# A change to a kernel

A Trainium2 kernel in raw Bass. Each change is traced through the code before it is run; then its result is given, and at the end why.

## The inputs

The reference program's inputs, by name, type and shape:

~~~text
x: float32 [4, 1024, 256]
ctx_1024: float32 [4, 64, 256]
g_xattn: float32 [2]
g_ffn: float32 [2]
L0_xattn_Wq: float32 [256, 256]
L0_xattn_Wk: float32 [256, 256]
L0_xattn_Wv: float32 [256, 256]
L0_xattn_Wo: float32 [256, 256]
L0_xattn_bo: float32 [256]
L0_ffn_routing_token: float32 [256]
L0_ffn_gamma_light: float32 [256]
L0_ffn_w1_light: float32 [256, 128]
L0_ffn_b1_light: float32 [128]
L0_ffn_w2_light: float32 [128, 256]
L0_ffn_b2_light: float32 [256]
L0_ffn_gamma_heavy: float32 [256]
L0_ffn_w1_heavy: float32 [256, 1024]
L0_ffn_b1_heavy: float32 [1024]
L0_ffn_w2_heavy: float32 [1024, 256]
L0_ffn_b2_heavy: float32 [256]
L1_xattn_Wq: float32 [256, 256]
L1_xattn_bq: float32 [256]
L1_xattn_Wk: float32 [256, 256]
L1_xattn_bk: float32 [256]
L1_xattn_Wv: float32 [256, 256]
L1_xattn_bv: float32 [256]
L1_xattn_Wo: float32 [256, 256]
L1_xattn_bo: float32 [256]
L1_ffn_weight: float32 [256, 256]
L1_ffn_bias: float32 [256]
L1_ffn_so_conv_w: float32 [64, 4]
L1_ffn_so_conv_b: float32 [64]
L1_ffn_so_gamma: float32 [64]
L1_ffn_so_beta: float32 [64]
L1_ffn_so_lin_w: float32 [256, 64]
L1_ffn_so_lin_b: float32 [256]
L1_ffn_si_conv_w: float32 [64, 4]
L1_ffn_si_conv_b: float32 [64]
L1_ffn_si_gamma: float32 [64]
L1_ffn_si_beta: float32 [64]
L1_ffn_si_lin_w: float32 [256, 64]
L1_ffn_si_lin_b: float32 [256]
~~~

## The kernel

This version passes the check below. Parts that the changes do not touch are left out, as marked.

~~~python
import math
from contextlib import ExitStack
import concourse.bass as bass
from concourse import mybir
F32 = mybir.dt.float32
F32R = mybir.dt.float32r
BF16 = mybir.dt.bfloat16
U32 = mybir.dt.uint32
ALU = mybir.AluOpType
ACT = mybir.ActivationFunctionType
AX_X = mybir.AxisListType.X
ds = bass.ds
P = 128
BATCH, TOKENS, DIM = 4, 1024, 256
KEYS, HEADS, HEAD_DIM = 64, 16, 16
KH = DIM // P
# ... lines 17 to 32 left out
class Chain:
    def __init__(self, eng, sem):
        self.eng, self.sem, self.base, self.k, self.i, self.per = eng, sem, 0, 0, None, 0
    def did(self, ins):
        ins.then_inc(self.sem, 1)
        self.k += 1
        return ins
    def at(self):
        return self.base + self.k if self.i is None else self.i * self.per + (self.base + self.k)
    def settle(self):
        self.eng.wait_ge(self.sem, self.at())
    def enter(self, i, per):
        self.base, self.k, self.i, self.per = self.base + self.k, 0, i, per
    def leave(self, trips):
        assert self.k == self.per, (self.k, self.per)
        self.base, self.k, self.i = self.base + trips * self.per, 0, None
def build(nc, A):
    with ExitStack() as ctx:
# ... lines 51 to 70 left out
        ctxT = ctxT.rearrange("p (k b r n) -> p k b r n", k=KH, b=BATCH, r=2)
        kvqo, Wk, Wv, Wq, Wo = [], [], [], [], []
        for l in range(2):
            whole, views = parts(f"kvqo{l}", [KH * DIM] * 4)
            kvqo.append(whole)
            for w, v in zip((Wk, Wv, Wq, Wo), views):
                w.append(v.rearrange("p (k n) -> p k n", k=KH))
        light_w, (w1l, w2l) = parts("light_w", [KH * LIGHT, DIM])
        w1l = w1l.rearrange("p (k n) -> p k n", k=KH)
        heavy_w, (w1h, w2h) = parts("heavy_w", [KH * HEAVY, HEAVY // P * DIM])
        w1h, w2h = w1h.rearrange("p (k n) -> p k n", k=KH), w2h.rearrange("p (m n) -> p m n", m=HEAVY // P)
        gate_all, (conv_bd, gate_w, lin_bd) = parts("gate_all", [KH * P, KH * DIM, 2 * DIM])
        conv_bd, gate_w = (w.rearrange("p (k n) -> p k n", k=KH) for w in (conv_bd, gate_w))
        ones16 = sb("ones16", [P, P], BF16)
        gates = sb("gates", [P, 4])
        v_bias, bias1 = sb("v_bias", [P, DIM]), sb("bias1", [P, DIM])
        BO0, BO1, B2_LIGHT, B2_HEAVY, SO_B, SI_B = range(6)
        bias_gates = sb("bias_gates", [3, 1])
        bias3 = sb("bias3", [P, 6, DIM], BF16)
        arena = sb("arena", [P, 10496])
        def at(first, words, pattern=None, **sizes):
            flat = arena[:, first:first + words]
            return flat.rearrange(pattern, **sizes) if pattern else flat
        DEN, PROBS, YT, H, HT, K16, KT, VALL, Q16, VD = 0, 1024, 3072, 4096, 5120, 6144, 8192, 8704, 9728, 10240
        qT, q_low = ([sb(f"{n}{i}", [P, KH, CHUNK], F32R) for i in range(2)] for n in ("qT", "q_low"))
        inv_den = at(DEN, 1024, "p (m n) -> p m n", m=KH)
        probs = at(PROBS, 2048, "p (a n) -> p a n", a=4)
        yT = at(YT, 1024, "p (m n) -> p m n", m=KH)
        h = at(H, 1024, "p (t d) -> p t d", t=CHUNK_TILES)
        hT = at(HT, 1024, "p (m n) -> p m n", m=KH)
        k16 = at(K16, 2048).bitcast(BF16).rearrange("p (b m h k) -> p b m h k", b=BATCH, m=KH, h=8)
        kT = at(KT, 512, "p (m b k) -> p m b k", m=KH, b=BATCH)
        kT_low = sb("kT_low", [P, KH, BATCH, KEYS])
        v_all = at(VALL, 1024, "p (b d) -> p b d", b=BATCH)
        k_diag, k_diag_low = (sb(n, [P, KH, 8, KEYS], F32R) for n in ("k_diag", "k_diag_low"))
        q16 = at(Q16, 512).bitcast(BF16).rearrange("p (m n) -> p m n", m=KH)
        v_diag = at(VD, 256, "p (h d) -> p h d", h=HEADS)
        heavy_gT = at(PROBS, 2048, "p (m n) -> p m n", m=HEAVY // P)
        light_gT = at(YT, 512)
        bias_rows = at(YT, 256)[0:6, :]
        bias_piece = [at(YT + 256 + 128 * k, 128).bitcast(BF16)[0:6, :] for k in range(3)]
        larger16 = [at(DEN + i * 512, 512).bitcast(BF16) for i in range(4)]
        picked = [at(H + i * 514, 514, "p (j d) -> p j d", j=2) for i in range(2)]
        pickedT = at(Q16, 512, "p (k n) -> p k n", k=KH)
        heavy_y = [at(DEN + i * 512, 512, "p (j d) -> p j d", j=2) for i in range(2)]
        row_stats = sb("row_stats", [P, CHUNK_TILES, 6])
        mean_var = sb("mean_var", [P, CHUNK_TILES, 2])
        var_eps = sb("var_eps", [P, CHUNK_TILES])
        minus_half = sb("minus_half", [P, CHUNK_TILES])
        rstd = sb("rstd", [P, CHUNK_TILES])
        minus_mean = sb("minus_mean", [P, CHUNK_TILES])
        shift = sb("shift", [P, CHUNK_TILES])
        max16 = sb("max16", [P, CHUNK_TILES, HEADS], BF16)
        maxT16 = sb("maxT16", [P, CHUNK], BF16)
        token_row = sb("token_row", [P, DIM])
        ROW = DIM + 1
        normed = sb("normed", [P, TILES, ROW])
        big = sb("big", [P, BATCH * TOKENS])
        logit_rows = big[:, :].rearrange("p (b n) -> p b n", b=BATCH)
        heavy_rows = [big[:, i * 8 * DIM:(i + 1) * 8 * DIM].rearrange("p (t d) -> p t d", t=8) for i in range(2)]
        route_stats = sb("route_stats", [P, CHUNK_TILES, 6])
        route_mv = sb("route_mv", [P, CHUNK_TILES, 2])
        route_var = sb("route_var", [P, 6, CHUNK_TILES])
        row_scale = sb("row_scale", [P, CHUNK_TILES])
        row_norm = sb("row_norm", [P, TILES])
        raw_dot = sb("raw_dot", [P, CHUNK_TILES])
        dot_out = big[:, 0:DIM]
        logit = sb("logit", [P, TILES])
        level = sb("level", [P, BATCH])
        top_logit = sb("top_logit", [P, BATCH])
        minus_a = sb("minus_a", [P, BATCH])
        log_sum = sb("log_sum", [P, BATCH])
        args = sb("args", [P, TILES + BATCH])
        exps = sb("exps", [P, TILES + BATCH])
        capped = sb("capped", [P, TILES])
        part_sum = sb("part_sum", [P, BATCH])
        eighth = sb("eighth", [P, P])
        diag4 = sb("diag4", [4, BATCH])
        col4 = sb("col4", [4, 1])
        score_of = sb("score_of", [P, TILES])
        pick = at(HT + 512, 4 * TILES, "p (a n) -> p a n", a=4)
        flag16 = sb("flag16", [P, TILES], BF16)
        count16 = sb("count16", [P, BATCH], BF16)
        slot = sb("slot", [P, TILES], U32)
        pick_gate = sb("pick_gate", [P, 2])
# ... lines 156 to 161 left out
        rows2 = [at(first, 1024, "p (t d) -> p t d", t=CHUNK_TILES) for first in (H, PROBS)]
        rowsT2 = [at(first, 1024, "p (m n) -> p m n", m=KH) for first in (HT, DEN)]
        hs = [at(i * 256, 256) for i in range(2)]
        hsT = [at(512 + i * 256, 256, "p (k n) -> p k n", k=KH) for i in range(2)]
        acts = [at(1024 + i * 128, 128) for i in range(2)]
        work = [at(1280 + i * 512, 512) for i in range(2)]
        expw = [at(first, 512) for first in (2304, 4096)]
        taken = at(2816, 512)
        out_part = at(3328, 256)
        sparse = at(3584, 256)
        sparseT = at(3840, 256, "p (k n) -> p k n", k=KH)
        top8 = at(4608, 64, "p (r b n) -> p r b n", r=4, b=2)
# ... lines 174 to 177 left out
        bank = [ctx.enter_context(nc.psum_tensor(f"bank{i}", [P, 512], F32)) for i in range(8)]
        F0, F1, M0, M1, S0, S1, YB, DB = bank
        front = [F0, F1]
        mid = [M0, M1]
        score = [S0, S1]
        out_banks = [YB, DB]
# ... lines 184 to 215 left out
        picked_in, stored = sem("picked_in"), sem("stored")
        gathered = [sem(f"gathered{b}") for b in range(BATCH)]
        heavy_room = sem("heavy_room")
        heavy_T, heavy_Tsb, heavy_h, heavy_g, heavy_o, heavy_done, mixed = (
            sem(n) for n in ("heavy_T", "heavy_Tsb", "heavy_h", "heavy_g", "heavy_o", "heavy_done", "mixed"))
        S = [{n: sem(f"{n}_{l}") for n in names} for l in range(2)]
# ... lines 222 to 234 left out
        def _(sp):
# ... lines 236 to 249 left out
            def load_picked(b):
                sp.wait_ge(scattered[b], 16 * 8)
                if b >= 2:
                    sp.wait_ge(heavy_T, b - 1)
                    sp.wait_ge(heavy_done, b - 1)
                sp.dma_start(picked[b % 2][:, :, :], rows_in[b].rearrange("(j p) d -> p j d", p=P))\
                  .then_inc(picked_in, 16)
                sp.wait_ge(picked_in, 16 * (b + 1))
            def store_heavy(b):
                sp.wait_ge(heavy_done, b + 1)
                sp.dma_start(rows_out[b].rearrange("(j p) d -> p j d", p=P), heavy_y[b % 2][:, :, :])\
                  .then_inc(stored, 16)
                sp.wait_ge(stored, 16 * (b + 1))
                sp.sem_inc(heavy_room, 1)
            sp.sem_inc(heavy_room, 2)
# ... lines 265 to 275 left out
        def _(pool):
# ... lines 277 to 282 left out
            def row_rstd(s, n):
                pool.wait_ge(s["stats"], n)
                if not (isinstance(n, int) and n == 1):
                    pool.wait_ge(s["h_ready"], n - 1)
                plain(pool)
                step.did(pool.tensor_scalar(var_eps[:, :], mean_var[:, :, 1], LN_EPS, None, ALU.add))
                step.did(pool.tensor_scalar(minus_mean[:, :], mean_var[:, :, 0], -1.0, None, ALU.mult))
                step.settle()
                step.did(pool.tensor_tensor(rstd[:, :], var_eps[:, :], minus_half[:, :], ALU.pow))
                step.settle()
                pool.tensor_tensor(shift[:, :], minus_mean[:, :], rstd[:, :], ALU.mult).then_inc(s["rstd_ready"], 1)
# ... lines 294 to 299 left out
            def row_scales(c):
# ... lines 301 to 303 left out
                step.did(pool.tensor_scalar(v[0], route_mv[:, :, 1], LN_EPS, None, ALU.add))
# ... lines 305 to 309 left out
                step.did(pool.tensor_tensor(v[3], v[2], route_mv[:, :, 1], ALU.mult))
                step.settle()
                plain(pool)
                step.did(pool.tensor_scalar(v[4], v[3], (1e-12 / 16.0) ** 2, None, ALU.max))
                step.settle()
                step.did(pool.tensor_tensor(v[5], v[4], minus_half[:, :], ALU.pow))
                step.settle()
                pool.tensor_tensor(row_scale[:, :], v[5], v[1], ALU.mult).then_inc(scale_ready, 1)
                pool.tensor_tensor(row_norm[:, ds(c * 4, 4)], v[5], v[4], ALU.mult).then_inc(scale_ready, 1)
            def route_rows():
                for k in range(0, TILES, 2):
                    if k % 8 == 0:
                        pool.wait_ge(rows_sb, 2 * (k // 8) + 2)
                    if k >= 4:
                        pool.wait_ge(counted, k - 3)
                    pool.tensor_scalar(larger16[k % 4], logit_rows[:, k // 8, :], logit[:, k:k + 1], None,
                                       ALU.is_lt).then_inc(compared[0], 1)
                def clear(i):
                    step.did(pool.memset(heavy_rows[i][:, :, :], 0.0))
                for n in range(2):
                    pool.wait_ge(compared[n], TILES // 2)
                for i in range(2):
                    clear(i)
                step.settle()
                keys16(S[1], range(BATCH))
                pool.wait_ge(slot_ready, 1)
                for b in range(BATCH):
                    for t in range(8 * b, 8 * b + 8):
                        pool.indirect_dma_start(rows_in[b], bass.IndirectOffsetOnAxis(ap=slot[:, t:t + 1], axis=0),
                                                normed[:, t, :], None, bounds_check=ROUTED - 1,
                                                oob_is_err=False).then_inc(scattered[b], 16)
                def gather(b):
                    pool.wait_ge(stored, 16 * (b + 1))
                    for t in range(8 * b, 8 * b + 8):
                        pool.indirect_dma_start(heavy_rows[b % 2][:, t - 8 * b, :], None, rows_out[b],
                                                bass.IndirectOffsetOnAxis(ap=slot[:, t:t + 1], axis=0),
                                                bounds_check=ROUTED - 1, oob_is_err=False).then_inc(gathered[b], 16)
                def add_heavy(b):
                    pool.wait_ge(gathered[b], 16 * 8)
                    pool.tensor_tensor(x[:, 8 * b:8 * b + 8, :], x[:, 8 * b:8 * b + 8, :], heavy_rows[b % 2][:, :, :],
# ... lines 350 to 362 stand in the diff
            def gate_norm():
                pool.wait_ge(G["bn_done"], 1)
                pool.wait_ge(G["bias_added"], CHUNKS)
                c = [bn_tmp[:, i:i + 1] for i in range(5)]
                step.did(pool.tensor_scalar(c[0], bn_mv[:, 1:2], BN_EPS, None, ALU.add))
                step.settle()
                step.did(pool.tensor_tensor(c[1], c[0], minus_half[:, 0:1], ALU.pow))
                step.settle()
                step.did(pool.tensor_tensor(c[2], c[1], bn_cols[:, 1:2], ALU.mult))
                step.settle()
                step.did(pool.tensor_tensor(c[3], c[2], bn_mv[:, 0:1], ALU.mult))
                step.settle()
                pool.tensor_tensor(c[4], bn_cols[:, 2:3], c[3], ALU.subtract).then_inc(G["bn_ready"], 1)
            def gate_tile(t, e):
                pool.wait_ge(G["top_ready"], t + 1)
                pool.wait_ge(G["sparseT_ps"], t)
                pool.wait_ge(G["part_ready"], t)
                plain(pool)
                step.did(pool.tensor_scalar(taken, work[e], FOUND / 2, None, ALU.is_lt))
                step.settle()
                pool.tensor_tensor(taken, taken, expw[e], ALU.mult).then_inc(G["taken_ready"], 1)
                pool.wait_ge(G["taken_ready"], t + 1)
                pool.tensor_tensor(sparse, taken[:, DIM:], normed[:, ds(t, 1), 0:DIM].rearrange("p a d -> p (a d)"), ALU.mult).then_inc(G["sparse_ready"], 1)
                pool.wait_ge(G["part_ready"], t + 1)
                rows = x[:, ds(t, 1), :].rearrange("p a d -> p (a d)")
                pool.tensor_tensor(rows, rows, out_part, ALU.add).then_inc(G["part_added"], 1)
            def gate_scales(c):
                pool.wait_ge(G["stats"], c + 1)
                plain(pool)
                step.did(pool.tensor_scalar(route_var[:, 0, :], route_mv[:, :, 1], LN_EPS, None, ALU.add))
                step.settle()
                pool.tensor_tensor(row_scale[:, :], route_var[:, 0, :], minus_half[:, :], ALU.pow).then_inc(G["rstd_ready"], 1)
                pool.wait_ge(G["h_ready"], c + 1)
                pool.wait_ge(gate_ready, 2)
                rows = x[:, ds(c * 4, 4), :]
                pool.tensor_tensor(rows, rows, bias1[:, :].unsqueeze(1).to_broadcast([P, CHUNK_TILES, DIM]),
                                   ALU.add).then_inc(G["bias_added"], 1)
            pool.wait_ge(set_ready, 1)
            pool.wait_ge(consts_in, 16)
            for l in range(2):
                s = S[l]
                if l == 0:
                    row_rstd(s, 1)
                    keys16(s, range(1))
                    row_rstd(s, 2)
                    keys16(s, range(1, BATCH))
                row_rstd(s, 3)
                with pool.Fori(1, CHUNKS - 2) as c:
                    step.enter(c - 1, 3 + (6 if l == 0 else 1))
                    row_rstd(s, c + 3)
                    scales = row_scales if l == 0 else gate_scales
                    scales(c - 1)
                    step.leave(CHUNKS - 3)
# ... lines 416 to 420 left out
            with pool.Fori(0, TILES // 2) as i:
                step.enter(i, 2)
                for e in range(2):
                    gate_tile(i * 2 + e, e)
                step.leave(TILES // 2)
        @block.scalar
        def _(act):
            act.dma_start(consts[:, :], A["consts"]).then_inc(consts_in, 16)
            act.dma_start(consts16[:, :], A["consts16"].bitcast(BF16)).then_inc(consts16_in, 16)
            act.dma_start(gates[:, :], A["gates"].partition_broadcast(P)).then_inc(gates_in, 16)
# ... lines 431 to 436 left out
            act.activation(gates[:, :], gates[:, :], ACT.Tanh).then_inc(gates_ready, 1)
# ... lines 438 to 446 left out
            def normalize(s, tile0, a):
                act.wait_ge(s["rstd_ready"], a + 1)
                if not (isinstance(a, int) and a == 0):
                    act.wait_ge(s["hT_ps"], a)
                for t in range(CHUNK_TILES):
                    ins = act.activation(h[:, t, :], x[:, ds(tile0 + t, 1), :].rearrange("p a d -> p (a d)"), ACT.Identity,
                                         bias=shift[:, t:t + 1], scale=rstd[:, t:t + 1])
                ins.then_inc(s["h_ready"], 1)
# ... lines 455 to 486 left out
            def chunk_step(s, l, step, c, e, ahead, nxt):
                for p in range(PAIRS):
                    exp(s, c, p)
                    if p == 3 and ahead:
                        normalize(s, c * 4 + 8, c + 2)
# ... lines 492 to 499 left out
                    evac_maxT(s, c + 1)
                if ahead:
                    evac_q(s, l, c + 2, e, 1)
            def ffn0():
                keys(S[1], 1)
                def save_rows(b):
                    for i in range(2):
                        act.wait_ge(rows_ps, 2 * b + i + 1)
                        act.activation(logit_rows[:, b, i * 512:(i + 1) * 512], score[i][:, :], ACT.Copy).then_inc(rows_sb, 1)
                save_rows(0)
                act.wait_ge(args_ready, 1)
                act.activation(exps[:, :], args[:, :], ACT.Exp).then_inc(exps_ready, 1)
                def copy_rows(n):
                    act.activation(h[:, :, :], normed[:, ds(n * 4, 4), 0:DIM], ACT.Copy).then_inc(copied, 1)
                def light_chunk(n, more):
                    act.wait_ge(light_T, n + 1)
                    for k in range(KH):
                        act.activation(hT[:, k, :], front[k][:, :], ACT.Copy).then_inc(light_Tsb, 1)
                    if more:
                        copy_rows(n + 1)
                    act.wait_ge(light_h, n + 1)
                    act.wait_ge(light_o, n * 2)
                    act.activation(light_gT, mid[0][:, :], ACT.Gelu, bias=ffn0_cols[:, 4:5]).then_inc(light_g, 1)
                def relevel(n):
                    act.wait_ge(sum_ready, n)
                    act.activation(log_sum[:, :], DB[:, 0:BATCH], ACT.Ln, scale=2.0 ** -LOG_SHIFT).then_inc(log_ready, 1)
                copy_rows(0)
                for n in range(len(ROUTE_BLOCKS)):
                    act.preload_act_table_set("gelu_and_others")
                    if n + 1 < len(ROUTE_BLOCKS):
                        with act.Fori(0, 2) as i:
                            light_chunk(i + 2 * n, True)
                    else:
                        light_chunk(CHUNKS - 2, True)
                        light_chunk(CHUNKS - 1, False)
                    act.preload_act_table_set("natural_log_exp_and_others")
                    relevel(sums_before[n + 1])
                    if n + 1 < len(ROUTE_BLOCKS):
                        save_rows(n + 1)
                        act.wait_ge(args_ready, n + 2)
# ... lines 540 to 552 stand in the diff
                if l == 1:
# ... lines 554 to 561 stand in the diff
                    evac_q(s, l, 0, 0, m)
                normalize(s, 4, 1)
                evac_hT(s, 1)
                for m in range(KH):
                    evac_q(s, l, 1, 1, m)
                evac_maxT(s, 0)
                with act.Fori(0, BATCH - 1) as b:
                    step.enter(b, 4)
                    for e in range(2):
                        chunk_step(s, l, step, b * 2 + e, e, True, True)
                    step.leave(BATCH - 1)
                for e in range(2):
                    chunk_step(s, l, step, CHUNKS - 2 + e, e, False, e == 0)
            def evac_rowsT(c, e):
                act.wait_ge(G["hT_ps"], c + 1)
                if not isinstance(c, int) or c >= 2:
                    act.wait_ge(G["sums_ps"], c - 1)
                for k in range(KH):
                    act.activation(rowsT2[e][:, k, :], rowsT_banks[e][k][:, :], ACT.Copy).then_inc(G["hT_sb"], 1)
            def save_sums(c, e):
                act.wait_ge(G["sums_ps"], c + 1)
                act.activation(groups[:, ds(c * CHUNK, CHUNK)], mid[e][:, :], ACT.Identity,
                               bias=bn_cols[:, 0:1]).then_inc(G["sums_sb"], 1)
            def activate(c):
                return act.activation(groups[:, ds(c * CHUNK, CHUNK)], groups[:, ds(c * CHUNK, CHUNK)], ACT.Gelu,
                                      bias=bn_tmp[:, 4:5], scale=bn_tmp[:, 2:3])
            def prepare_rows(t, e):
                act.wait_ge(G["hsT_ps"], t)
                act.activation(hs[e], normed[:, ds(t, 1), 0:DIM].rearrange("p a d -> p (a d)"), ACT.Copy).then_inc(G["hs_ready"], 1)
            def prepare_acts(t, e):
                act.wait_ge(G["logit_ps"], t)
                act.activation(acts[e], groups[:, ds(t * P, P)], ACT.Copy).then_inc(G["acts_ready"], 1)
            def evac_hs(t, e):
                act.wait_ge(G["hsT_ps"], t + 1)
                act.wait_ge(G["full_ps"], t)
                act.activation(hsT[e], F0[:, 0:2 * P].rearrange("p (k n) -> p k n", k=KH), ACT.Copy).then_inc(G["hsT_sb"], 1)
            def save_logits(t, e):
                act.wait_ge(G["logit_ps"], t + 1)
                if not (isinstance(t, int) and t == 0):
                    act.wait_ge(G["taken_ready"], t - 1)
                act.activation(work[e], mid[e][:, :], ACT.Copy).then_inc(G["work_ready"], 1)
# ... lines 603 to 626 left out
            with act.Fori(1, CHUNKS // 2) as i:
# ... lines 628 to 638 left out
            with act.Fori(1, CHUNKS) as c:
                step.enter(c - 1, 1)
                step.did(activate(c))
                step.leave(CHUNKS - 1)
# ... lines 643 to 647 left out
            with act.Fori(1, TILES // 2 - 1) as i:
# ... lines 649 to 654 left out
        def _(dve):
# ... lines 656 to 667 left out
            def row_stats_of(s, tile0, n, step):
# ... lines 669 to 675 left out
                for t in range(CHUNK_TILES):
                    ins = dve.bn_aggr(mean_var[:, t, :], row_stats[:, t, :])
                ins.then_inc(s["stats"], 1)
# ... lines 679 to 685 left out
            def divide(s, c, m):
# ... lines 687 to 691 left out
                dve.tensor_tensor(yT[:, m, :], YB[:, :], inv_den[:, m, :], ALU.mult).then_inc(s["y_ready"], 1)
            def add_to_x(s, c, g):
                dve.wait_ge(s["o_ps"], c * 2 + (g + 1))
                rows = x[:, ds(c * 4 + 2 * g, 2), :].rearrange("p a d -> p (a d)")
                dve.tensor_tensor(rows, rows, mid[g][:, :], ALU.add).then_inc(s["x_new"], 1)
            def low_part(out, total, high, bias):
                if bias is None:
                    return dve.tensor_tensor(out, total, high, ALU.subtract)
                return dve.scalar_tensor_tensor(out=out, in0=total, scalar=bias, in1=high, op0=ALU.add, op1=ALU.subtract)
# ... lines 701 to 711 left out
            def key_diagonal(s, b, first, out, part):
                if not first:
# ... lines 714 to 717 left out
            def value_diagonal(s, b, first):
                if not first:
# ... lines 720 to 722 left out
            def chunk_step(s, l, c, e, b, ahead, nxt, before):
                for p in range(PAIRS):
                    if nxt:
                        row_max(s, c + 1, p)
                    if p == 0 and ahead and e == 0 and s is S[1]:
# ... lines 728 to 730 left out
                    if p == 2 and before:
                        route_stats_of(c - 1) if s is S[0] else gate_stats_of(c - 1)
                    if p == 5:
                        divide(s, c, 0)
                    if p == 6 and before:
                        route_logits_of(c - 1) if s is S[0] else gate_rows_of(c - 1)
# ... lines 737 to 748 left out
            def route_stats_of(c):
# ... lines 750 to 756 left out
                for t in range(CHUNK_TILES):
                    ins = dve.bn_aggr(route_mv[:, t, :], route_stats[:, t, :])
                ins.then_inc(route_stats_ready, 1)
# ... lines 760 to 776 left out
            def cross_max(n):
                dve.wait_ge(cross_ps, n + 1)
                step.did(dve.tensor_reduce(col4[:, :], YB[0:BATCH, 0:P], AX_X, ALU.max))
# ... lines 780 to 789 left out
            def route_iteration(sums):
# ... lines 791 to 793 left out
                dve.tensor_reduce(part_sum[:, :], by_batch(capped[:, :]), AX_X, ALU.add).then_inc(part_ready, 1)
# ... lines 795 to 799 left out
            def light_to_x(n, g):
                dve.wait_ge(light_o, n * 2 + (g + 1))
                rows = x[:, ds(n * 4 + 2 * g, 2), :].rearrange("p a d -> p (a d)")
                dve.tensor_tensor(rows, rows, score[g][:, :], ALU.add).then_inc(light_added, 1)
            def route():
# ... lines 805 to 809 left out
                step.did(dve.tensor_copy(top_logit[:, :], YB[:, P:P + BATCH]))
                step.settle()
                exp_args()
                for n, iters in enumerate(ROUTE_BLOCKS):
# ... lines 814 to 816 left out
                    def route_round(i, first=False):
                        for j in range(CHUNK_ITERS):
                            route_iteration(i * CHUNK_ITERS + (sums_before[n] + 1 + j))
                            if j in (2, 4) and not first:
# ... lines 821 to 823 left out
                    if n == 0:
                        route_round(0, first=True)
                        route_round(1)
                    else:
                        with dve.Fori(0, 2) as i:
                            step.enter(i, CHUNK_ITERS)
                            route_round(i)
                            step.leave(2)
# ... lines 832 to 834 left out
                    step.did(dve.tensor_scalar(log_sum[:, :], log_sum[:, :], LOG_SHIFT * math.log(2.0), None, ALU.add))
                    step.settle()
                    step.did(dve.scalar_tensor_tensor(out=minus_a[:, :], in0=log_sum[:, :], scalar=ROUTE_EPS, in1=level[:, :],
                                                      op0=ALU.mult, op1=ALU.add))
# ... lines 839 to 849 left out
                key, larger, equal, take = (pick[:, i, :] for i in range(4))
                step.did(dve.tensor_scalar(key, args[:, 0:TILES], LOG_TINY, None, ALU.max))
                dve.wait_ge(counted, TILES)
                step.did(dve.tensor_scalar(take, counts_ps, ROUTED - 0.5, 1.0, ALU.is_gt, ALU.mult))
                step.settle()
                step.did(dve.scalar_tensor_tensor(out=larger, in0=take, scalar=1e4, in1=key, op0=ALU.mult, op1=ALU.add))
                step.settle()
                dve.tensor_reduce(part_sum[:, :], by_batch(larger), AX_X, ALU.min, negate=True).then_inc(cross_in, 1)
                cross_max(1)
                step.did(dve.tensor_scalar(level[:, :], YB[:, P:P + BATCH], -1.0, None, ALU.mult))
                step.settle()
                step.did(dve.tensor_tensor(by_batch(larger), by_batch(key), spread(level[:, :]), ALU.is_gt))
                step.did(dve.tensor_tensor(by_batch(equal), by_batch(key), spread(level[:, :]), ALU.is_equal))
                step.settle()
                step.did(dve.tensor_copy(flag16[:, :], equal))
                step.did(dve.tensor_reduce(part_sum[:, :], by_batch(larger), AX_X, ALU.add))
                step.settle()
                dve.tensor_copy(count16[:, :], part_sum[:, :]).then_inc(flags_ready, 1)
                dve.wait_ge(prefix_ready, 1)
                step.did(dve.tensor_scalar(minus_a[:, :], M1[:, 0:BATCH], -1.0, float(ROUTED), ALU.mult, ALU.add))
                step.settle()
                step.did(dve.tensor_tensor(by_batch(take), by_batch(M0[:, 0:TILES]), spread(minus_a[:, :]), ALU.is_lt))
                step.settle()
                step.did(dve.tensor_tensor(take, take, equal, ALU.mult))
                step.settle()
                step.did(dve.tensor_tensor(take, take, larger, ALU.add))
                step.settle()
                dve.tensor_copy(flag16[:, :], take).then_inc(flags_ready, 1)
                dve.wait_ge(prefix_ready, 2)
                step.did(dve.scalar_tensor_tensor(out=take, in0=M0[:, 0:TILES], scalar=float(ROUTED), in1=take,
                                                  op0=ALU.is_lt, op1=ALU.mult))
                step.did(dve.tensor_tensor(key, M0[:, 0:TILES], slot_base[:, 0, :], ALU.add))
                step.settle()
                step.did(dve.tensor_tensor(key, key, take, ALU.mult))
                step.settle()
                step.did(dve.tensor_tensor(key, key, slot_base[:, 1, :], ALU.add))
                step.settle()
                dve.wait_ge(score_ready, 1)
                step.did(dve.tensor_copy(normed[:, :, DIM], score_of[:, :]))
# ... lines 889 to 917 stand in the diff
                    dve.tensor_scalar(w1l[:, k, :], w1l[:, k, :], ffn0_cols[:, k:k + 1], None, ALU.mult).then_inc(ffn0_ready, 1)
                    dve.tensor_scalar(w1h[:, k, :], w1h[:, k, :], ffn0_cols[:, 2 + k:3 + k], None, ALU.mult).then_inc(ffn0_ready, 1)
                dve.tensor_scalar(w2l[:, :], w2l[:, :], gates[:, 1:2], None, ALU.mult).then_inc(ffn0_ready, 1)
            def gate_stats_of(c):
                dve.wait_ge(S[1]["x_new"], c * 2 + 2)
                dve.wait_ge(G["rstd_ready"], c)
                plain(dve)
                for t in range(CHUNK_TILES):
                    step.did(dve.bn_stats(route_stats[:, t, :], x[:, ds(c * 4 + t, 1), :].rearrange("p a d -> p (a d)")))
                step.settle()
                plain(dve)
                for t in range(CHUNK_TILES):
                    ins = dve.bn_aggr(route_mv[:, t, :], route_stats[:, t, :])
                ins.then_inc(G["stats"], 1)
            def gate_rows_of(c):
                dve.wait_ge(G["rstd_ready"], c + 1)
                for t in range(CHUNK_TILES):
                    step.did(dve.tensor_scalar(normed[:, ds(c * 4 + t, 1), 0:DIM].rearrange("p a d -> p (a d)"),
                                               x[:, ds(c * 4 + t, 1), :].rearrange("p a d -> p (a d)"),
                                               route_mv[:, t, 0:1], row_scale[:, t:t + 1], ALU.subtract, ALU.mult))
                step.settle()
                dve.sem_inc(G["h_ready"], 1)
            def gate_copy(c, e):
                if not isinstance(c, int) or c >= 2:
                    dve.wait_ge(G["hT_ps"], c - 1)
                dve.tensor_copy(rows2[e], normed[:, ds(c * 4, 4), 0:DIM]).then_inc(G["copied"], 1)
            def group_stats(c):
                dve.wait_ge(G["sums_sb"], c + 1)
                plain(dve)
                step.did(dve.bn_stats(bn_parts[:, ds(c * 6, 6)], groups[:, ds(c * CHUNK, CHUNK)]))
            def gate_tile(t, e):
                dve.wait_ge(G["work_ready"], t + 1)
                for r in range(4):
                    for br in range(2):
                        cols = work[e][:, br * DIM:(br + 1) * DIM]
                        if r:
                            dve.wait_ge(top_step, t * 16 + (4 * r + br - 1))
                        dve.max(top8[:, r, br, :], cols).then_inc(top_step, 1)
                    for br in range(2):
# ... lines 957 to 974 left out
                dve.wait_ge(G["taken_ready"], t + 1)
                dve.wait_ge(G["part_added"], t)
                dve.scalar_tensor_tensor(out=out_part, in0=score[e][:, 0:DIM], scalar=inv_sum[e][:, 0:1], in1=taken[:, 0:DIM],
                                         op0=ALU.mult, op1=ALU.mult).then_inc(G["part_ready"], 1)
            def add_in(t, e):
                dve.wait_ge(G["in_ps"], t + 1)
                dve.wait_ge(G["part_added"], t + 1)
                rows = x[:, ds(t, 1), :].rearrange("p a d -> p (a d)")
                dve.scalar_tensor_tensor(out=rows, in0=out_banks[e][:, 0:DIM], scalar=inv_sum[e][:, 1:2], in1=rows,
                                         op0=ALU.mult, op1=ALU.add).then_inc(G["x_new"], 1)
            def gate_layer():
                gate_copy(0, 0)
                gate_copy(1, 1)
                with dve.Fori(1, CHUNKS // 2) as i:
                    step.enter(i - 1, 2)
                    for e in range(2):
                        gate_copy(i * 2 + e, e)
                        group_stats(i * 2 + e - 2)
                    step.leave(CHUNKS // 2 - 1)
                group_stats(CHUNKS - 2)
                group_stats(CHUNKS - 1)
                step.settle()
                dve.bn_aggr(bn_mv[:, :], bn_parts[:, :]).then_inc(G["bn_done"], 1)
                for t in range(TILES):
                    gate_tile(t, t % 2)
                add_in(TILES - 2, 0)
                out_branch(TILES - 1, 1)
                add_in(TILES - 1, 1)
            def values(s, l):
                keys_low(s, l)
                for b in range(BATCH):
                    dve.wait_ge(s["v_ps"], b + 1)
                    if l == 0:
                        dve.tensor_copy(v_all[:, b, :], mid[b % 2][:, 0:DIM]).then_inc(s["v_sb"], 1)
                    else:
                        dve.tensor_tensor(v_all[:, b, :], mid[b % 2][:, 0:DIM], v_bias[:, :], ALU.add).then_inc(s["v_sb"], 1)
            s0 = S[0]
            dve.wait_ge(x_in[0], 16)
            for l in range(2):
# ... lines 1014 to 1025 stand in the diff
                    values(s, l)
                if l == 0:
                    dve.wait_ge(x_in[1], 16)
                row_stats_of(s, 4, 1, step)
                for m in range(KH):
                    queries_low(s, l, 0, 0, m)
                for j in range(8):
                    row_max(s, 0, j)
                dve.wait_ge(s["v_sb"], BATCH)
                dve.wait_ge(s["k_low"], KH)
                key_diagonal(s, 0, True, k_diag, kT)
                key_diagonal(s, 0, True, k_diag_low, kT_low)
                for m in range(KH):
                    queries_low(s, l, 1, 1, m)
                value_diagonal(s, 0, True)
                if l == 0:
                    dve.wait_ge(bias_in, 16)
                    dve.wait_ge(gates_ready, 2)
                    split_biases()
                dve.wait_ge(attn_w_in[l], 16)
                dve.tensor_scalar(Wo[l][:, :, :], Wo[l][:, :, :], gates[:, 2 * l:2 * l + 1], None, ALU.mult).then_inc(wo_ready, 1)
                if l == 0:
                    dve.wait_ge(x_in[2], 16)
                    dve.wait_ge(route_in, 48)
                def chunk_pair(b, ahead, first):
                    for e in range(2):
                        chunk_step(s, l, b * 2 + e, e, b, ahead, ahead or e == 0, before=not (first and e == 0))
                chunk_pair(0, True, True)
                if l == 0:
                    gate_ffn0()
                with dve.Fori(1, BATCH - 1) as b:
                    step.enter(b - 1, 8 + (26 if l == 0 else 16))
                    chunk_pair(b, True, False)
                    step.leave(BATCH - 2)
                chunk_pair(BATCH - 1, False, False)
                if l == 0:
                    route_stats_of(CHUNKS - 1)
                    values(S[1], 1)
                    route_logits_of(CHUNKS - 1)
                else:
# ... lines 1066 to 1069 left out
        def _(pe):
            def keys_values(s, l):
# ... lines 1072 to 1076 left out
                for b in range(BATCH):
                    if b >= 2:
                        pe.wait_ge(s["v_sb"], b - 1)
                    elif l == 1:
                        pe.wait_ge(S[0]["x_new"], 2 * CHUNKS)
# ... lines 1082 to 1100 left out
            def max_scores(s, l, n, first, b, j):
# ... lines 1102 to 1105 left out
                masked = l == 0 and first and t == 0
# ... lines 1107 to 1134 left out
            def weigh_values(s, c, p):
# ... lines 1136 to 1139 left out
                pe.matmul(YB[r:r + 32, :], v_diag[:, 2 * p:2 * p + 2, :].rearrange("p h d -> p (h d)"), probs[:, p % 4, :],
# ... lines 1141 to 1186 left out
            def cross_max(n):
                pe.wait_ge(cross_in, n + 1)
                pe.transpose(YB[0:BATCH, 0:P], part_sum[:, :], ident[:, :]).then_inc(cross_ps, 1)
                pe.wait_ge(cross_diag, n + 1)
                pe.matmul(YB[:, P:P + BATCH], eighth[0:4, :], diag4[:, :], start=True, stop=True).then_inc(cross_out, 1)
# ... lines 1192 to 1209 left out
            def light_piece(n, j, b, first):
# ... lines 1211 to 1217 left out
                if j < CHUNK_TILES and not first:
# ... lines 1219 to 1238 left out
            def ffn0():
                pe.wait_ge(attn_w_in[1], 16)
                keys_values(S[1], 1)
# ... lines 1242 to 1256 left out
                def route_round(n, i, first=False):
                    for j in range(CHUNK_ITERS):
                        sum_parts(i * CHUNK_ITERS + (sums_before[n] + 2 + j))
                        light_piece(i + 2 * n, j, n, first)
                for n, iters in enumerate(ROUTE_BLOCKS):
                    sum_parts(sums_before[n] + 1)
                    pe.wait_ge(rows_sb, 2 * n + 2)
                    if n == 0:
                        route_round(0, 0, first=True)
                        route_round(0, 1)
                    else:
                        with pe.Fori(0, 2) as i:
# ... lines 1269 to 1278 left out
                with pe.Fori(0, BATCH // 2) as i:
                    for e in range(2):
                        b = i * 2 + e
                        pe.wait_ge(picked_in, b * 16 + 16)
                        pe.wait_ge(heavy_Tsb, b)
                        for k in range(KH):
                            for j in range(2):
                                mm = pe.transpose(F0[:, (2 * k + j) * P:(2 * k + j + 1) * P],
                                                  picked[e][:, j, k * P:(k + 1) * P], ident[:, :])
                        mm.then_inc(heavy_T, 1)
                        pe.wait_ge(heavy_Tsb, b + 1)
                        for m in range(HEAVY // P):
                            if m >= 4:
                                pe.wait_ge(heavy_g, b * 8 + (m - 3))
                            for k in range(KH):
                                mm = pe.matmul(heavy_banks[m % 4][:, 0:ROUTED], w1h[:, k, m * P:(m + 1) * P], pickedT[:, k, :],
                                               start=(k == 0), stop=(k == KH - 1))
                            mm.then_inc(heavy_h, 1)
                        pe.wait_ge(heavy_g, b * 8 + 8)
                        pe.wait_ge(heavy_done, b)
                        for j in range(2):
                            out = YB[:, j * DIM:(j + 1) * DIM]
# ... lines 1301 to 1305 left out
                        mm.then_inc(heavy_o, 1)
# ... lines 1307 to 1309 left out
            for l in range(2):
                s = S[l]
# ... lines 1312 to 1329 left out
                with pe.Fori(0, BATCH - 1) as b:
# ... lines 1331 to 1353 left out
            with pe.Fori(1, CHUNKS // 2) as i:
# ... lines 1355 to 1359 left out
            def prepare(t, e):
                pe.wait_ge(G["hs_ready"], t + 1)
                pe.wait_ge(G["hsT_sb"], t)
                for k in range(KH):
                    mm = pe.transpose(F0[:, k * P:(k + 1) * P], hs[e][:, k * P:(k + 1) * P], ident[:, :])
# ... lines 1365 to 1397 left out
            with pe.Fori(1, TILES // 2 - 1) as i:
# ... lines 1399 to 1403 left out
def host_arrays(inp):
# ... lines 1405 to 1416 left out
    d["gates"] = np.stack([np.asarray(inp["g_xattn"])[0], np.asarray(inp["g_ffn"])[0],
                           np.asarray(inp["g_xattn"])[1], np.asarray(inp["g_ffn"])[1]])
    d["bias_gates"] = d["gates"][[0, 2, 1]].reshape(3, 1)
# ... lines 1420 to 1458 left out
~~~

## The check

Each version is built for the chip and then run in the instruction-level simulator with its race detector on. The run must end, and the outputs must be finite and agree with the reference within bounds. A version can fail by a data race, a semaphore race, a deadlock, NaN or inf, wrong values, a read of memory that it has not written, or a refusal by the build. The simulator fills memory that was never written with NaN and refuses most reads of bytes that still belong to an earlier tile. The race detector takes semaphore waits and drains, with what follows from them, as order. Queue order serves between TensorE's matmuls and transposes, except in the row-tile case below; on another engine it does not order a compute instruction's write after an earlier compute instruction's read, whatever the distance. It also counts as data races, when nothing orders them, two engines on one PSUM bank and 32-partition quadrant, reads included; two matmuls from different row tiles of one tiling mode into one bank and quadrant; and two Pool instructions in which different Q7 cores both read or both write the same 16 partitions, the cores being counted from each operand's start partition. A wait on an engine's compute instruction covers its earlier compute instructions. Most reads of SBUF or PSUM bytes last written under another tensor's name are refused, padding included.

## Change 1, to the kernel above

~~~diff
--- before.py
+++ after.py
@@ -350,13 +350,14 @@
                                        ALU.add).then_inc(mixed, 1)
                 pool.wait_ge(light_added, 2 * CHUNKS)
                 for b in range(BATCH - 1):
+                    if b == 2:
+                        row_rstd(S[1], 1)
                     gather(b)
                     add_heavy(b)
                     if b < 2:
                         pool.wait_ge(mixed, b + 1)
                         clear(b)
                         step.settle()
-                row_rstd(S[1], 1)
                 row_rstd(S[1], 2)
                 gather(BATCH - 1)
                 add_heavy(BATCH - 1)
@@ -540,13 +541,17 @@
                         act.activation(exps[:, :], args[:, :], ACT.Exp).then_inc(exps_ready, 1)
                 act.wait_ge(score_arg, 1)
                 act.activation(score_of[:, :], args[:, 0:TILES], ACT.Exp).then_inc(score_ready, 1)
-                with act.Fori(0, BATCH) as b:
+                def heavy(b):
                     for m in range(HEAVY // P):
                         act.wait_ge(heavy_h, b * 8 + (m + 1))
                         if m == 0:
                             act.wait_ge(heavy_o, b)
                         act.activation(heavy_gT[:, m, :], heavy_banks[m % 4][:, 0:ROUTED], ACT.Gelu,
                                        bias=ffn0_cols[:, 5 + m:6 + m]).then_inc(heavy_g, 1)
+                with act.Fori(0, BATCH - 1) as b:
+                    heavy(b)
+                normalize(S[1], 0, 0)
+                heavy(BATCH - 1)
             step = Chain(act, act_step)
             for l in range(2):
                 s = S[l]
@@ -554,8 +559,8 @@
                     ffn0()
                 act.sem_inc(s["pv"], 4)
                 act.preload_act_table_set("natural_log_exp_and_others")
-                normalize(s, 0, 0)
                 if l == 0:
+                    normalize(s, 0, 0)
                     keys(s, l)
                 evac_hT(s, 0)
                 for m in range(KH):
@@ -889,29 +894,24 @@
                 step.did(dve.tensor_copy(slot[:, :], key))
                 step.settle()
                 dve.sem_inc(slot_ready, 1)
-            def heavy():
-                with dve.Fori(0, BATCH // 2) as i:
-                    step.enter(i, 2 * 3)
-                    for e in range(2):
-                        b = i * 2 + e
-                        dve.wait_ge(heavy_T, b + 1)
-                        dve.wait_ge(heavy_h, b * 8)
-                        dve.tensor_copy(pickedT[:, :, :], F0[:, :].rearrange("p (k n) -> p k n", k=KH)).then_inc(heavy_Tsb, 1)
-                        dve.wait_ge(picked_in, b * 16 + 16)
-                        dve.wait_ge(heavy_done, b)
-                        step.did(dve.tensor_scalar(pick_gate[:, :], picked[e][:, :, DIM], -1.0, 1.0, ALU.mult, ALU.add))
-                        step.settle()
-                        step.did(dve.tensor_tensor(pick_gate[:, :], pick_gate[:, :], picked[e][:, :, DIM], ALU.add))
-                        step.settle()
-                        step.did(dve.tensor_scalar(pick_gate[:, :], pick_gate[:, :], gates[:, 1:2], None, ALU.mult))
-                        step.settle()
-                        dve.wait_ge(heavy_o, b + 1)
-                        dve.wait_ge(heavy_room, b + 1)
-                        for j in range(2):
-                            ins = dve.tensor_scalar(heavy_y[e][:, j, :], YB[:, j * DIM:(j + 1) * DIM], pick_gate[:, j:j + 1], None,
-                                                    ALU.mult)
-                        ins.then_inc(heavy_done, 1)
-                    step.leave(BATCH // 2)
+            def heavy(b, e):
+                dve.wait_ge(heavy_T, b + 1)
+                dve.wait_ge(heavy_h, b * 8)
+                dve.tensor_copy(pickedT[:, :, :], F0[:, :].rearrange("p (k n) -> p k n", k=KH)).then_inc(heavy_Tsb, 1)
+                dve.wait_ge(picked_in, b * 16 + 16)
+                dve.wait_ge(heavy_done, b)
+                step.did(dve.tensor_scalar(pick_gate[:, :], picked[e][:, :, DIM], -1.0, 1.0, ALU.mult, ALU.add))
+                step.settle()
+                step.did(dve.tensor_tensor(pick_gate[:, :], pick_gate[:, :], picked[e][:, :, DIM], ALU.add))
+                step.settle()
+                step.did(dve.tensor_scalar(pick_gate[:, :], pick_gate[:, :], gates[:, 1:2], None, ALU.mult))
+                step.settle()
+                dve.wait_ge(heavy_o, b + 1)
+                dve.wait_ge(heavy_room, b + 1)
+                for j in range(2):
+                    ins = dve.tensor_scalar(heavy_y[e][:, j, :], YB[:, j * DIM:(j + 1) * DIM], pick_gate[:, j:j + 1], None,
+                                            ALU.mult)
+                ins.then_inc(heavy_done, 1)
             def gate_ffn0():
                 dve.wait_ge(ffn0_in, 32)
                 for k in range(KH):
@@ -1014,12 +1014,15 @@
                 s = S[l]
                 if l == 1:
                     route()
-                    heavy()
+                    for b in range(BATCH - 1):
+                        heavy(b, b % 2)
                     dve.wait_ge(gate_in, 16)
                     dve.tensor_scalar(gate_w[:, :, :], gate_w[:, :, :], gates[:, 3:4], None, ALU.mult).then_inc(gate_ready, 1)
                     dve.tensor_scalar(bias1[:, :], bias1[:, :], gates[:, 3:4], None, ALU.mult).then_inc(gate_ready, 1)
                     dve.wait_ge(mixed, 1)
                 row_stats_of(s, 0, 0, step)
+                if l == 1:
+                    heavy(BATCH - 1, 1)
                 if l == 0:
                     dve.wait_ge(consts_in, 16)
                 if l == 0:
~~~

### Trace

1. Hunks in order.
 - Pool `route_rows`: `row_rstd(S[1], 1)` moves from after the `BATCH - 1` loop to the head of trip b == 2. It touches `var_eps`, `minus_mean`, `rstd`, `shift`, `S[1]["stats"]` and `rstd_ready`.
 - Scalar `ffn0`: the `Fori(0, BATCH)` body becomes `heavy(b)`. Trips 0 to 2 stay in the loop, then `normalize(S[1], 0, 0)`, then `heavy(3)`. It touches `h`, `x`, `heavy_gT`, `heavy_g`, `h_ready`.
 - Scalar layer loop: `normalize(s, 0, 0)` now runs there only for l == 0.
 - Vector `heavy`: the `Fori` becomes a plain function `heavy(b, e)`. It touches `pickedT`, `pick_gate`, `picked`, `heavy_y`, `YB`, `F0`.
 - Vector layer loop: `heavy(0..2)`, then the gate scaling and `mixed`, then `row_stats_of(s, 0, 0, step)`, then `heavy(3, 1)`.

2. Pool, progress. Does the earlier `row_rstd(S[1], 1)` wait on something behind it? It waits for `stats >= 1`. Vector gives that after heavy(0), heavy(1), heavy(2), `gate_in` and `dve.wait_ge(mixed, 1)`. Pool has by then passed `add_heavy(0)` and `add_heavy(1)`, so `mixed` reaches 2. Those need `stored` 16 and 32, that is, heavy_done 1 and 2. Vector heavy(2) needs `heavy_room >= 3`, which is the initial 2 plus `store_heavy(0)`. Nothing there needs Pool's trip b == 2. No cycle is printed. Where the `gate_in` load is issued is left out (lines 236 to 249 and 265 to 275 among others); if it stood behind the last store there would be a cycle, but no printed line says so.

3. Pool, data. `row_rstd` writes `rstd` and `shift`, last read by layer 0's `normalize` calls. Scalar ran those long before `copy_rows`, and the path through the light and heavy phases (`light_added`, `stored`) puts Pool's write behind them. For n == 1 the `h_ready` wait is skipped, as before. `row_rstd(S[1], 2)` then waits for stats 2 and h_ready 1. Vector's `row_stats_of(s, 4, 1, step)` follows heavy(3), and h_ready 1 comes from the moved `normalize`. Neither needs `gather(3)`, which stands after it on Pool.

4. Are the `x` rows final for the early statistics and the early `normalize`? Chunk 0 uses token tiles 0 to 3. `add_heavy(0)` updates `x[:, 0:8, :]` and raises `mixed` to 1; Vector waits for that before the statistics, and Scalar receives `rstd_ready` through stats. `add_heavy(1)` and later touch tiles 8 and up. That closes.

5. Scalar, progress for the last batch. After loop trip b = 2, which ends with `heavy_h` at 24, `normalize(S[1], 0, 0)` waits for `rstd_ready >= 1`. Heavy(2) on Vector needs `heavy_o` 3, which PE gives after `heavy_g` 24, and Scalar has issued all of those. So `rstd_ready` arrives. PE in b = 3 blocks at m = 4 on `heavy_g >= 25`, which comes after `normalize`; Vector's statistics come before its heavy(3) and do not need that matmul. No cycle.

6. Vector's unrolled chain. The old loop used `step.enter(i, 2 * 3)` and `leave`; now each heavy does three `step.did` with `i` None, so `at()` is `base + k`. Three calls give 9 and heavy(3) gives 3 more, with literal waits. The indices `e = b % 2` are 0, 1, 0 and then 1, matching `picked[b % 2]` and `heavy_y[b % 2]` in the SP code. That closes.

7. What does the early `normalize` overwrite? Its output is `h[:, t, :]`, with `h = at(H, 1024, ...)` and H = 4096: arena words 4096 to 5119. The other view on that ground is `picked = [at(H + i * 514, 514, ...)]`: `picked[0]` is words 4096 to 4609 and `picked[1]` words 4610 to 5123. So `h` covers all of `picked[0]` and all but the last four words of `picked[1]`. Batch 3 is held in `picked[3 % 2] = picked[1]`.

8. Is batch 3 finished with `picked[1]` when `normalize` writes? Three accesses matter.
 - DMA write: `load_picked(3)` waits for `scattered[3]`, heavy_T 2 and heavy_done 2, then fills words 4610 to 5123.
 - PE reads: `pe.transpose(F0[...], picked[e][:, j, k * P:(k + 1) * P], ident)` for b = 3, after `picked_in >= 64` and `heavy_Tsb >= 3`. It raises `heavy_T` to 4.
 - Vector reads: `picked[e][:, :, DIM]` in heavy(3), columns at words 4610 + 256 = 4866 and 4866 + 257 = 5123. Word 4866 lies in `h[:, 3, :]`, words 4864 to 5119.

9. Does any wait put Scalar's write behind those reads? Before the write, Scalar has seen `heavy_h >= 24`, `heavy_o >= 2` and `rstd_ready >= 1`. `heavy_h` 24 is PE's last first-stage matmul of b = 2, before the b = 3 transposes. `rstd_ready` 1 follows Vector's heavy(2), hence `heavy_o` 3 and heavy_done 3; again PE's b = 3 transposes come afterwards in the PE queue. `picked_in` 64 and `heavy_T` 4 are waited for by neither Scalar nor Pool beforehand. `normalize` with a == 0 skips even the `hT_ps` wait.

10. Does the opposite direction hold, the reads after the write? PE waits before the b = 3 transposes for `picked_in` and `heavy_Tsb` only. Vector's heavy(3) passes `heavy_T` 4, `heavy_h` 24, `picked_in` 64 and heavy_done 3 before its first `pick_gate` read. None comes from Scalar's `normalize`; `heavy_g` 25 and up does, but is reached only later. In fact Vector issues its statistics and goes straight into heavy(3) while Pool computes `rstd` and Scalar writes `h`. The Trainium skill's architecture page calls engines independent processors synchronised only by semaphores, and unsynchronised access to one memory a real hazard.

11. Did the older order have it too? There, `normalize` came after Scalar's heavy for b = 3 (`heavy_h` 32, so the transposes were over) and after stats, which Vector produced after all of heavy(3). Both reads were covered. The moves removed both covers together.

12. Other consequences, briefly. On a schedule where `h` lands before PE's transposes, batch 3 would be computed from wrong rows; where the DMA lands after `normalize`, chunk 0 of layer 1's `h` is damaged. Both would be finite wrong values. The activation function Identity is used while the gelu set is loaded; the Trainium skill's ScalarE page says cheap filler functions such as copy and identity appear in every set, so that closes. `F0` and `YB` are unaffected by the early `normalize`, whose output is SBUF.

13. Weighing. The overlap of `h` with `picked[1]` is plain arithmetic, and no semaphore orders Scalar's write with PE's and Vector's reads of batch 3, in either direction. The race detector counts this whatever the timing, so it ranks ahead of wrong values. A deadlock through `gate_in` rests on unseen lines only. The forecast is a data race on arena words 4610 to 5119, between `normalize(S[1], 0, 0)` and the last heavy batch.

Verdict before the run: it fails with a data race (chance of passing: 3 in 100).

### Result

The version failed with a data race.

~~~text
RaceCondition: Single-core race (core 0)
WRITE(arena) without proper synchronization with prior op READ(arena) which is PE instruction #1359, but this WRITE is only synchronized with PE instructions through #1358.
Prior Instruction I-6982 :  PE Matmult wait:S[heavy_Tsb]>=R[PE_tmp_6921] out=[dt.float32@bank0_set:[[512, 128], [1, 128]]] in=[dt.float32@consts_set:[[980, 128], [1, 128]], dt.float32@arena_set+4610:[[10496, 128], [1, 128]]] start_tensor_calc=True stop_tensor_calc=True is_transpose=True tile_size=(128, 128) tile_position=(0, 0) 
Current Instruction I-1296 : ACT Activation out=[dt.float32@arena_set+4608:[[10496, 128], [1, 256]]] in=[dt.float32@x_set+512:[[8192, 128], [1, 256]], dt.float32@shift_set+2:[[4, 128], [1, 1]], dt.float32@rstd_set+2:[[4, 128], [1, 1]], 0] func=ActivationFunctionType.Identity 
~~~

## Trying a fix

Steps 7 to 9 found it. ACT's I-1296 writes `h[:, 2, :]`, arena words 4608 to 4863; PE's I-6982, #1359, reads `picked[1]` from 4610, and ACT is synchronized only through #1358. `picked[1]` needs words outside `h`: YT offers them once the light matmuls finish.

~~~diff
--- before.py
+++ after.py
@@ -111,5 +111,5 @@
         bias_piece = [at(YT + 256 + 128 * k, 128).bitcast(BF16)[0:6, :] for k in range(3)]
         larger16 = [at(DEN + i * 512, 512).bitcast(BF16) for i in range(4)]
-        picked = [at(H + i * 514, 514, "p (j d) -> p j d", j=2) for i in range(2)]
+        picked = [at(first, 514, "p (j d) -> p j d", j=2) for first in (H, YT)]
         pickedT = at(Q16, 512, "p (k n) -> p k n", k=KH)
         heavy_y = [at(DEN + i * 512, 512, "p (j d) -> p j d", j=2) for i in range(2)]
@@ -250,4 +250,6 @@
             def load_picked(b):
                 sp.wait_ge(scattered[b], 16 * 8)
+                if b == 1:
+                    sp.wait_ge(light_o, 2 * CHUNKS)
                 if b >= 2:
                     sp.wait_ge(heavy_T, b - 1)
~~~

`picked[1]` becomes words 3072 to 3585, clear of `h` and of `heavy_gT`, which ends at 3071. `picked[0]` is finished before `normalize` through `heavy_h` 24 and `rstd_ready` 1. The new SP wait puts the load after PE's reads of `light_gT`; layer 1's `yT` comes after heavy(3). The risks are a left-out user of the YT words, the unseen place of the last light output, and another early overlap in layer 1 that this race hid. Chance of passing: 85 in 100.

The patched version passed the check.

The run confirms that `h` no longer meets a live batch; the patched version was not run on a chip. The patch cures the fault by separate bytes and keeps the early `normalize`. That `light_o` 16 covers the reads of `light_gT` is inferred from `act.wait_ge(light_o, n * 2)`, which stands before each rewrite of `light_gT`; PE's own lines are left out, and no run tested that wait alone. Whether the new wait ever holds the batch 1 load back also rests on left-out lines. Scalar could instead wait for batch 3's transposes and gate read before `normalize` (not run).

## Why change 1 failed

The rule, from the check's statement and the message, is that waits and drains, with what follows from them, order two engines; time between their instructions does not. Before the change, Scalar's `heavy_h` 32 covered PE's reads of the last batch, and statistics taken after all of Vector's heavy work covered its gate read. A chip could be harmed: the architecture page calls unsynchronised access a real hazard, and an early `h` would give PE wrong rows (not run).

The trace in hindsight. Steps 7 to 9 decided it. Step 7 is wrong that `picked` is the other view on that ground: `rows2[0]`, `expw[1]` and `top8` lie there too, but their printed uses are in the later gate layer, so the verdict stands. Step 11 names correctly what protected the older order.

Step 2's doubt about `gate_in` rested on left-out lines; the patched version keeps that order and ran to the end, which settles it for the simulator. The Vector read at 4866 and the DMA load in steps 8 and 12 are not named by the message; the patched version moves both off `h`.

To carry over. When an instruction is moved ahead of the last trip of a loop, list every view of the arena words it writes. Where the last trip uses those words, check that waits order the moved write against that trip's reads and loads, and not only against the trip before.
